# A change to a kernel

A Trainium2 kernel in raw Bass. Each change is traced through the code before it is run; then its result is given, and at the end why.

## The inputs

From the reference program:

~~~python
kernel_name = 'mk_gnn_preln_d4_gnn_r32_2ae8ce'
~~~

The reference program's inputs, by name, type and shape:

~~~text
x: float32 [3125, 128]
src: int32 [53125]
dst: int32 [53125]
edge_weight: float32 [53125]
L0_gnn_W: float32 [128, 128]
L0_gnn_b: float32 [128]
L1_gnn_fw1: float32 [5, 32, 128]
L1_gnn_fb1: float32 [5, 128]
L1_gnn_fw2: float32 [5, 128, 128]
L1_gnn_fb2: float32 [5, 128]
L1_gnn_lin1_w: float32 [5, 128, 128]
L1_gnn_lin2_w: float32 [5, 128, 128]
L1_gnn_lin2_b: float32 [5, 128]
L1_gnn_ln_g: float32 [5, 128]
L1_gnn_ln_b: float32 [5, 128]
L2_gnn_gate_w: float32 [1, 256]
L2_gnn_gate_b: float32 [1]
L3_gnn_W: float32 [128, 128]
L3_gnn_b: float32 [128]
~~~

## The kernel

This version passes the check below. Parts that the changes do not touch are left out, as marked.

~~~python
from contextlib import ExitStack
import math
import concourse.bass as bass
from concourse import mybir
F32 = mybir.dt.float32
I32 = mybir.dt.int32
BF16 = mybir.dt.bfloat16
ALU = mybir.AluOpType
ACT = mybir.ActivationFunctionType
AX = mybir.AxisListType.X
P = 128
N_NODES = 3125
N_EDGES = 53125
D = 128
DEPTH = 5
RADIAL = 32
CUTOFF = 5.0
EPS = 1e-5
# ... lines 19 to 28 stand in the diff
TILES = -(-N_NODES // P)
SIZES = (3, 6, 6, 6, 4)
FIRST = tuple(sum(SIZES[:b]) for b in range(len(SIZES)))
BATCHES = len(SIZES)
assert sum(SIZES) == TILES and max(SIZES) * P <= 2 * 512
NPAD = TILES * P
TAIL = N_NODES - (TILES - 1) * P
MAX_PASSES = -(-N_NODES // WIN)
POOL_MEANS = (2, 3, 4)
POOL_BATCHES = (3, 4)
ROW2 = D + 4
def build(nc, a, out):
    ctx = ExitStack()
    with ctx:
        def sb(name, shape, dt=F32):
            return ctx.enter_context(nc.sbuf_tensor(name, shape, dt))
        def pb(name):
            return ctx.enter_context(nc.psum_tensor(name, [P, 2 * 512], F32))
# ... lines 47 to 52 stand in the diff
        ones_bf = sb("ones_bf", [P, P], BF16)
# ... lines 54 to 56 left out
        win = sb("win", [P, WIN])
        pass_i = sb("pass_i", [P, MAX_PASSES], I32)
# ... lines 59 to 65 stand in the diff
        c_t = sb("c_t", [P, GROUPS * CH])
        turns_i = sb("turns_i", [P, GROUPS * CH], I32)
        dst0 = sb("dst0", [P, GROUPS * CH])
        dst_rel = sb("dst_rel", [P, GROUPS * CH])
# ... lines 70 to 75 left out
        base_i = sb("base_i", [P, GROUPS], I32)
        span_max = sb("span_max", [P, 1])
# ... lines 78 to 103 stand in the diff
        mv = sb("mv", [P, TILES, 2])
# ... lines 105 to 111 left out
        w3T = sb("w3T", [P, D])
# ... lines 113 to 119 stand in the diff
        nfb1_l = sb("nfb1_l", [P, 1])
        fw2 = sb("fw2", [P, DEPTH, D])
        fb2 = sb("fb2", [P, DEPTH, D])
# ... lines 123 to 129 left out
        row_b = sb("row_b", [P, DEPTH, D])
        row_b_l = sb("row_b_l", [P, D])
        gate_w = sb("gate_w", [P, 2])
        gate_wb = sb("gate_wb", [P, P])
        gate_b = sb("gate_b", [P, 1])
# ... lines 135 to 142 stand in the diff
        x_loaded = [sem(f"x_loaded{b}") for b in range(BATCHES)]
# ... lines 144 to 151 left out
        windows_ps = sem("windows_ps")
# ... lines 153 to 164 stand in the diff
        sum_full = sem("sum_full")
        sum_free = sem("sum_free")
        gate_in = sem("gate_in")
        gate_full = sem("gate_full")
        filter_ready = sem("filter_ready")
# ... lines 170 to 180 stand in the diff
        mean_full = sem("mean_full")
# ... lines 182 to 203 left out
        score_full = sem("score_full")
# ... lines 205 to 212 stand in the diff
            return row.unsqueeze(1).broadcast_to([P, n, D])
# ... lines 214 to 230 left out
            def own(ins):
                ins.then_inc(done, 1)
                eng.wait_ge(done, 1)
                eng.sem_inc(done, -1)
# ... lines 235 to 289 left out
        with nc.Block() as block:
            @block.sync
            def _(sp):
                def load(dst, src, done=edges_loaded):
                    sp.dma_start(dst, src).then_inc(done, 16)
                full = (GROUPS - 1) * GROUP
                sp.wait_ge(pads_set, 1)
# ... lines 297 to 305 left out
                load(dst_row[GROUPS - 1:GROUPS, LAST:GROUP],
                     a["dst"][N_EDGES - (GROUP - LAST):N_EDGES].rearrange("(a e) -> a e", a=1))
# ... lines 308 to 322 stand in the diff
                load_weight(lin1[:, :, :], a["L1_gnn_lin1_w"].rearrange("l k d -> k l d"))
                load_weight(lin2[:, :, :], a["L1_gnn_lin2_w"].rearrange("l k d -> k l d"))
                for dst, src in ((fb2, "fb2"), (lb2, "lin2_b"), (ln_g, "ln_g"), (ln_b, "ln_b")):
                    load_weight(dst[:, :, :], a["L1_gnn_" + src].partition_broadcast(P))
                load_weight(ln_gT[:, :], a["L1_gnn_ln_g"].rearrange("l d -> d l"), turned=True)
# ... lines 328 to 335 stand in the diff
                for b in range(BATCHES):
# ... lines 337 to 347 left out
            def _(pool):
# ... lines 349 to 354 left out
                pool.affine_select(out=ident[:, :], in_=ident[:, :], compare_op=ALU.not_equal, fill=1.0,
                                   base=0, pattern=[[-1, P]], channel_multiplier=1).then_inc(consts_made, 1)
# ... lines 357 to 364 left out
            def _(dve):
# ... lines 366 to 369 left out
                dve.memset(w_e[:, :], 0.0).then_inc(pads_set, 1)
                dve.memset(ones[:, :], 1.0)
# ... lines 372 to 379 stand in the diff
                dve.tensor_copy(win[:, :], win_i[:, :])
# ... lines 381 to 386 left out
                    centring_ready(dve, b)
# ... lines 388 to 395 stand in the diff
                dve.tensor_copy(least_b[:, :], least[:, 0:1].broadcast_to([GROUPS, P]))
                dve.tensor_copy(span_b[:, :], most[:, 0:1].broadcast_to([GROUPS, P])).then_inc(spans_spread, 1)
# ... lines 398 to 405 left out
                dve.tensor_tensor(dst0_g, dst0_g, base0[:, :].unsqueeze(2).broadcast_to([P, GROUPS, CH]), ALU.subtract)
        with nc.Block() as block:
# ... lines 408 to 417 stand in the diff
                    n = SIZES[b] if b < BATCHES - 1 else SIZES[b] - 1
                    sp.dma_start(out[FIRST[b] * P:(FIRST[b] + n) * P, :].rearrange("(t p) d -> p t d", p=P),
                                 x[:, FIRST[b]:FIRST[b] + n, :]).then_inc(stored, 16)
                sp.dma_start(out[(TILES - 1) * P:N_NODES, :], x[0:TAIL, TILES - 1, :]).then_inc(stored, 16)
                sp.wait_ge(stored, 16 * (BATCHES + 1))
            @block.gpsimd
            def _(pool):
                n_pass = pool.value_load(passes_i[0:1, 0:1], min_val=1, max_val=MAX_PASSES)
                own = own_of(pool, pool_own)
                def gather(tab, width):
# ... lines 428 to 442 stand in the diff
                    for b in POOL_MEANS:
                        pool.tensor_tensor(pos[:, nodes(b)], agg[:, nodes(b)], deg[:, nodes(b)], ALU.mult).then_inc(mean_full, 1)
                gather(table, D)
                with pool.Fori(0, DEPTH - 1):
                    gather(table, D)
                    means()
                    for b in POOL_BATCHES:
# ... lines 450 to 452 left out
                        pool.tensor_tensor(part, part, over_tiles(row_b_l[:, :], SIZES[b]), ALU.add).then_inc(tab_full_pool, 1)
                gather(table, D)
                means()
                for b in range(BATCHES):
                    pool.wait_ge(normed, 1)
                    pool.sem_inc(normed, -1)
                    pool.tensor_tensor(tiles(y, b), tiles(y, b), over_tiles(ln_g[:, DEPTH - 1, :], SIZES[b]), ALU.mult).then_inc(gained, 1)
# ... lines 460 to 462 left out
            def _(pe):
                n_pass = pe.value_load(passes_i[0:1, 0:1], min_val=1, max_val=MAX_PASSES)
                def prepare_weights():
                    pe.wait_ge(loaded, 16 * N_LOADS)
                    pe.transpose(pA[:, 0:P], w0[:, :], ident[:, :])
                    pe.transpose(pB[:, 0:P], w3[:, :], ident[:, :]).then_inc(w_turned, 1)
                    pe.wait_ge(w_taken, 1)
                    pe.sem_inc(w_taken, -1)
                    for l in range(DEPTH):
                        pe.matmul(pA[:, l * D:(l + 1) * D], fb1_ln2[:, l, :], fw2[:, l, :], start=True, stop=True)
                        last = pe.matmul(pB[:, l * D:(l + 1) * D], neg_ln2[:, :], lin2[:, l, :], start=True, stop=True)
                    last.then_inc(sums_ps, 1)
                    pe.wait_ge(fold_in, 1)
                    pe.sem_inc(fold_in, -1)
                    for l in range(1, DEPTH):
# ... lines 478 to 535 stand in the diff
                            pe.wait_ge(ready, 1)
# ... lines 537 to 541 left out
                        for k in range(SIZES[b]):
                            to, at = ps[:, k * D:(k + 1) * D], agg[:, tile_nodes(b, k)]
                            mm = pe.transpose(to, at, ident[:, :]) if weights is None else \
                                pe.matmul(to, at, weights, start=True, stop=True)
                        mm.then_inc(lin_full, 1)
# ... lines 547 to 613 left out
                def source_scores(b):
# ... lines 615 to 620 left out
                    mm.then_inc(col_full, 1)
# ... lines 622 to 624 left out
                for b in range(BATCHES):
# ... lines 626 to 630 left out
                    for at in range(0, n, 512):
                        mm = pe.matmul(ps[:, at:min(at + 512, n)], gate_wb[:, :], yT[:, at:min(at + 512, n)],
                                       start=True, stop=True)
# ... lines 634 to 640 stand in the diff
                plain_edges()
# ... lines 642 to 645 left out
            def _(act):
                n_pass = act.value_load(passes_i[0:1, 0:1], min_val=1, max_val=MAX_PASSES)
                def own(ins):
                    ins.then_inc(act_own, 1)
# ... lines 650 to 673 stand in the diff
                    act.activation(dst, dst, ACT.Ln, bias=1.0).then_inc(full, 1)
                def turned(b, ps):
                    act.wait_ge(yT_ps, 1)
                    act.sem_inc(yT_ps, -1)
                    act.activation(node_work[:, nodes(b)], ps[:, 0:SIZES[b] * P], ACT.Copy).then_inc(yT_full, 1)
                def next_table(maps):
# ... lines 680 to 701 left out
                    if maps:
                        act.wait_ge(rstd_full, 1)
                        act.sem_inc(rstd_full, -1)
                        for b in POOL_BATCHES:
                            for k, t in enumerate(tiles_in(b)):
                                ins = act.activation(table_rows[:, t, 0:D], table_rows[:, t, 0:D], ACT.Copy,
                                                     scale=rstd[:, t:t + 1])
                            ins.then_inc(scaled, 1)
                    for b in range(BATCHES):
# ... lines 711 to 713 left out
                        else:
                            act.wait_ge(tab_full, 1)
# ... lines 716 to 732 stand in the diff
                guess_power(act, pos[:, :], deg[:, 0:NPAD], -1.0)
                with act.Fori(0, DEPTH - 1):
# ... lines 735 to 737 left out
                for b in range(BATCHES):
# ... lines 739 to 741 left out
                    act.activation(node_work[:, nodes(b)], node_work[:, nodes(b)], ACT.Ln, bias=1.0).then_inc(log_full, 1)
# ... lines 743 to 745 left out
                for b in range(BATCHES):
# ... lines 747 to 749 left out
                    ins.then_inc(normed, 1)
# ... lines 751 to 762 left out
                for b in range(BATCHES):
                    act.wait_ge(rows_full, 1)
                    act.sem_inc(rows_full, -1)
                    own(act.activation(score[:, nodes(b)], rows_ps[b % 2][:, 0:SIZES[b] * P], ACT.Copy))
# ... lines 767 to 777 stand in the diff
# ... lines 778 to 780 left out
            def _(dve):
                n_pass = dve.value_load(passes_i[0:1, 0:1], min_val=1, max_val=MAX_PASSES)
                def own(ins):
# ... lines 784 to 792 stand in the diff
                    dve.sem_inc(angle_full, 1)
                    dve.wait_ge(loaded, 16 * N_LOADS)
# ... lines 795 to 801 left out
                    dve.tensor_copy(w3T[:, :], pB[:, 0:P]).then_inc(w_taken, 1)
# ... lines 803 to 831 left out
                def next_pass():
# ... lines 833 to 945 stand in the diff
                    return tile[:, :].unsqueeze(2).broadcast_to([P, TILES, D])
# ... lines 947 to 961 left out
                for b in range(BATCHES):
                    part = tiles(table_rows, b)[:, :, 0:D]
                    dve.tensor_tensor(part, part, per_tile(rstd[:, cols(b)]), ALU.mult).then_inc(tab_full, 1)
# ... lines 965 to 1056 left out
                for b in range(BATCHES):
                    part = tiles(table_rows, b)
# ... lines 1059 to 1061 left out
                    dve.tensor_scalar(part[:, :, D:D + 1], rows_ps[b % 2][:, 0:SIZES[b]].unsqueeze(2), gate_b[:, 0:1], None,
                                      ALU.add).then_inc(tab_full, 1)
# ... lines 1064 to 1070 stand in the diff
                    for k, t in enumerate(tiles_in(b)):
                        ins = dve.scalar_tensor_tensor(x[:, t, :], turned_ps[b % 2][:, k * D:(k + 1) * D], dcol[:, t:t + 1],
# ... lines 1073 to 1106 left out
~~~

## The check

Each version is built for the chip and then run in the instruction-level simulator with its race detector on. The run must end, and the outputs must be finite and agree with the reference within bounds. A version can fail by a data race, a semaphore race, a deadlock, NaN or inf, wrong values, a read of memory that it has not written, or a refusal by the build. The simulator fills memory that was never written with NaN and refuses most reads of bytes that still belong to an earlier tile.

## Change 1, to the kernel above

~~~diff
--- before.py
+++ after.py
@@ -19,10 +19,12 @@
 LN2 = math.log(2.0)
 CH = 8
 GROUP = CH * P
-Q = 4
 GROUPS = -(-N_EDGES // GROUP)
-TURNS = GROUPS // Q
-assert GROUPS == TURNS * Q
+PAIRS = GROUPS // 2
+assert GROUPS == 2 * PAIRS
+HALF = CH // 2
+RING = 10
+BASIS_RING = 4
 LAST = N_EDGES - (GROUPS - 1) * GROUP
 LAST_P, LAST_J = LAST // CH, LAST % CH
 WIN = 80
@@ -47,6 +49,7 @@
         def sem(name):
             return ctx.enter_context(nc.semaphore(name))
         table = nc.dram_tensor("table", [NPAD, D], F32, kind="Internal").ap()
+        basis_d = nc.dram_tensor("basis_d", [P, PAIRS, 512], F32, kind="Internal").ap()
         table2 = nc.dram_tensor("table2", [NPAD, ROW2], F32, kind="Internal").ap()
         ident = sb("ident", [P, P])
         ones = sb("ones", [P, P])
@@ -59,7 +62,7 @@
         pass_at = sb("pass_at", [P, MAX_PASSES])
         offset_i = sb("offset_i", [P, 1], I32)
         neg_offset = sb("neg_offset", [P, 1])
-        src_i = sb("src_i", [P, (GROUPS + Q) * CH], I32)
+        src_i = sb("src_i", [P, GROUPS * CH], I32)
         dst_i = sb("dst_i", [P, GROUPS * CH], I32)
         w_e = sb("w_e", [P, GROUPS * CH])
         c_e = sb("c_e", [P, GROUPS * CH])
@@ -78,26 +81,25 @@
         pass_hit = sb("pass_hit", [P, MAX_PASSES])
         passes_f = sb("passes_f", [P, 1])
         passes_i = sb("passes_i", [P, 1], I32)
-        basis = sb("basis", [P, TURNS * GROUP])
-        staged_src = sb("staged_src", [P, Q, CH], I32)
-        rows = sb("rows", [P, Q, CH, ROW2])
+        basis = sb("basis", [P, BASIS_RING, 512])
+        staged_src = sb("staged_src", [P, RING, CH], I32)
+        rows = sb("rows", [P, RING, CH, ROW2])
         table_rows = rows[:, :, :, :].rearrange("p q j w -> p (q j) w")
         onehot = sb("onehot", [P, 2, CH, WIN], BF16)
         scatter = sb("scatter", [P, 2, CH, WIN])
-        gate = sb("gate", [P, CH, WIN])
-        work = sb("work", [P, 4, 2, 512])
-        slog = work[:, 0, :, :]
-        hidden = work[:, 1, :, :]
-        filt = work[:, 2, :, :]
-        msg = work[:, 3, :, :]
-        node_work = work[:, :, :, :].rearrange("p a h e -> p (a h e)")
-        pos = sb("pos", [P, NPAD])
+        gate = sb("gate", [P, 2, CH, WIN])
+        hidden = sb("hidden", [P, 4, 512])
+        msg = sb("msg", [P, 4, 2, 512])
+        raw = msg
+        node_work = msg[:, :, :, :].rearrange("p a h e -> p (a h e)")
+        pos_wide = sb("pos", [P, NPAD + WIN])
+        pos = pos_wide[:, 0:NPAD]
         x = sb("x", [P, TILES, D])
         y = sb("y", [P, TILES, D])
         agg = sb("agg", [P, NPAD + WIN])
         deg = sb("deg", [P, NPAD + WIN])
         dst_row = agg[0:GROUPS, 0:GROUP].bitcast(I32)
-        score = basis[:, 0:NPAD + WIN]
+        score = pos_wide[:, :]
         deg_col = sb("deg_col", [P, TILES])
         dcol = sb("dcol", [P, TILES])
         stats = sb("stats", [P, TILES, 6])
@@ -113,7 +115,7 @@
         b0 = sb("b0", [P, D])
         b3 = sb("b3", [P, D])
         fw1 = sb("fw1", [P, DEPTH, D])
-        fw1_q = sb("fw1_q", [P, Q, D])
+        fw1_l = sb("fw1_l", [P, D])
         fb1 = sb("fb1", [P, DEPTH])
         fb1_l = sb("fb1_l", [P, 1])
         nfb1 = sb("nfb1", [P, DEPTH])
@@ -135,8 +137,10 @@
         fb1_ln2, lnb_wide, glin = (pos[:, n * DEPTH * D:(n + 1) * DEPTH * D].rearrange("p (l d) -> p l d", d=D)
                                    for n in range(3))
         pA, pB, pC, pD = pb("pA"), pb("pB"), pb("pC"), pb("pD")
-        sum_ps = (pC[:, 0:WIN], pC[:, 512:512 + WIN])
-        deg_sum_ps = (pD[:, 0:WIN], pD[:, 512:512 + WIN])
+        hid_ps = (pA[:, 0:512], pA[:, 512:1024], pB[:, 0:512], pB[:, 512:1024])
+        filt_ps = (pC[:, 0:512], pC[:, 512:1024])
+        sum_ps = (pD[:, 0:WIN], pD[:, 512:512 + WIN])
+        deg_sum_ps = (pC[:, 0:WIN], pC[:, 512:512 + WIN])
         turned_ps = (pA, pB)
         rows_ps = (pC, pD)
         edges_loaded = sem("edges_loaded")
@@ -153,12 +157,14 @@
         w_turned = sem("w_turned")
         w_taken = sem("w_taken")
         sums_ps = sem("sums_ps")
-        basis_w = sem("basis_w")
+        raw_in = [sem(f"raw_in{n}") for n in range(4)]
+        basis_out = [sem(f"basis_out{n}") for n in range(BASIS_RING)]
+        basis_in = [sem(f"basis_in{n}") for n in range(BASIS_RING)]
         angle_full = sem("angle_full")
         sine_full = sem("sine_full")
-        gathers = [sem(f"gathers{q}") for q in range(Q)]
-        gathered = [sem(f"gathered{q}") for q in range(Q)]
-        staged = [sem(f"staged{q}") for q in range(Q)]
+        gathers = [sem(f"gathers{s}") for s in range(RING)]
+        gathered = [sem(f"gathered{s}") for s in range(RING)]
+        staged = [sem(f"staged{s}") for s in range(RING)]
         table_dma = sem("table_dma")
         table_ready = sem("table_ready")
         scatter_full = sem("scatter_full")
@@ -170,11 +176,12 @@
         bias_ready = sem("bias_ready")
         deg_full = sem("deg_full")
         deg_ps = sem("deg_ps")
-        hid_full = [sem(f"hid_full{h}") for h in range(2)]
-        slog_full = [sem(f"slog_full{h}") for h in range(2)]
-        ssp_full = [sem(f"ssp_full{h}") for h in range(2)]
-        filt_full = [sem(f"filt_full{h}") for h in range(2)]
-        msg_full = [sem(f"msg_full{h}") for h in range(2)]
+        hid_full = [sem(f"hid_full{n}") for n in range(4)]
+        slog_full = sem("slog_full")
+        ssp_full = sem("ssp_full")
+        filt_full = sem("filt_full")
+        filt_free = sem("filt_free")
+        msg_full = sem("msg_full")
         agg_whole = sem("agg_whole")
         stats_made = sem("stats_made")
         abs_full = sem("abs_full")
@@ -205,8 +212,12 @@
         tab_full = sem("tab_full")
         x_done = sem("x_done")
         stored = sem("stored")
-        def per_chunk(tile, at):
-            return tile[:, bass.ds(at, CH)].unsqueeze(2).broadcast_to([P, CH, WIN])
+        def strip(g, h):
+            return 2 * h + g % 2
+        def msg_of(g, h):
+            return msg[:, g % 4, h, :]
+        def per_chunk(tile, g):
+            return tile[:, g * CH:(g + 1) * CH].unsqueeze(2).broadcast_to([P, CH, WIN])
         def over_chunks(row):
             return row.unsqueeze(1).broadcast_to([P, CH, WIN])
         def over_tiles(row, n):
@@ -308,15 +319,13 @@
                 edges(dst_i, a["dst"])
                 edges(src_i, a["src"])
                 edges(w_e, a["edge_weight"])
-                load(src_i[:, GROUPS * CH:(GROUPS + Q) * CH].rearrange("p (g j) -> p g j", j=CH),
-                     a["src"][0:Q * GROUP].rearrange("(g p j) -> p g j", p=P, j=CH))
                 def load_weight(dst, src, turned=False):
                     sp.dma_start(dst, src, allow_slow_non_contiguous=turned).then_inc(loaded, 16)
                 load_weight(w0[:, :], a["L0_gnn_W"])
                 load_weight(w3[:, :], a["L3_gnn_W"])
                 load_weight(b0[:, :], a["L0_gnn_b"].partition_broadcast(P))
                 load_weight(b3[:, :], a["L3_gnn_b"].partition_broadcast(P))
-                for q in range(Q):
+                for q in range(4):
                     load_weight(fw1[q * RADIAL:(q + 1) * RADIAL, :, :], a["L1_gnn_fw1"].rearrange("l r d -> r l d"))
                 load_weight(fb1[:, :], a["L1_gnn_fb1"].rearrange("l d -> d l"), turned=True)
                 load_weight(fw2[:, :, :], a["L1_gnn_fw2"].rearrange("l k d -> k l d"))
@@ -328,8 +337,8 @@
                 load_weight(ln_bT[:, :], a["L1_gnn_ln_b"].rearrange("l d -> d l"), turned=True)
                 load_weight(gate_w[:, :], a["L2_gnn_gate_w"].rearrange("a (s d) -> d (a s)", d=D), turned=True)
                 load_weight(gate_b[:, :], a["L2_gnn_gate_b"].partition_broadcast(P))
-            N_EDGE_LOADS = 3 + 9 + 1
-            N_LOADS = 4 + Q + 4 + 4 + 4
+            N_EDGE_LOADS = 3 + 9
+            N_LOADS = 4 + 4 + 4 + 4 + 4
             @block.scalar
             def _(act):
                 act.wait_ge(x_pad_set, 1)
@@ -372,8 +381,6 @@
                 dve.memset(ones_bf[:, :], 1.0)
                 dve.memset(neg_ln2[:, :], -LN2)
                 dve.memset(one_dth[:, :], 1.0 / D)
-                dve.memset(fw1_q[:, :, :], 0.0)
-                dve.memset(basis[(Q - 1) * RADIAL:P, (TURNS - 1) * GROUP + LAST:TURNS * GROUP], 0.0)
                 dve.memset(deg[:, :], 0.0)
                 dve.memset(rows[:, :, :, D:ROW2], 0.0)
                 dve.wait_ge(consts_made, 1)
@@ -388,8 +395,8 @@
                 deviations(dve)
                 scaled_table(dve)
                 dve.wait_ge(edges_loaded, 16 * N_EDGE_LOADS)
-                for q in range(Q):
-                    dve.tensor_copy(staged_src[:, q, :], src_i[:, q * CH:(q + 1) * CH])
+                for s in range(RING):
+                    dve.tensor_copy(staged_src[:, s, :], src_i[:, s * CH:(s + 1) * CH])
                 dve.tensor_reduce(least[:, :], dst_row[:, :], AX, ALU.min)
                 own(dve.tensor_reduce(most[:, :], dst_row[:, :], AX, ALU.max))
                 own(dve.tensor_tensor(most[:, :], most[:, :], least[:, :], ALU.subtract))
@@ -408,10 +415,12 @@
             @block.sync
             def _(sp):
                 n_pass = sp.value_load(passes_i[0:1, 0:1], min_val=1, max_val=MAX_PASSES)
-                with sp.Fori(0, n_pass * ((DEPTH + 3) * TURNS)) as n:
-                    for q in range(Q):
-                        sp.wait_ge(gathers[q], n * (CH * 16) + CH * 16)
-                        sp.sem_inc(gathered[q], 1)
+                with sp.Fori(0, n_pass * (DEPTH + 3)) as n:
+                    for g in range(GROUPS):
+                        s = g % RING
+                        uses = len(range(s, GROUPS, RING))
+                        sp.wait_ge(gathers[s], n * (uses * CH * 16) + (g // RING + 1) * CH * 16)
+                        sp.sem_inc(gathered[s], 1)
                 for b in range(BATCHES):
                     sp.wait_ge(x_done, 1)
                     sp.sem_inc(x_done, -1)
@@ -428,15 +437,15 @@
                     pool.wait_ge(table_ready, 1)
                     pool.sem_inc(table_ready, -1)
                     with pool.Fori(0, n_pass):
-                        with pool.Fori(0, TURNS):
-                            for q in range(Q):
-                                pool.wait_ge(staged[q], 1)
-                                pool.sem_inc(staged[q], -1)
-                                for j in range(CH):
-                                    pool.indirect_dma_start(
-                                        out=rows[:, q, j, 0:width], out_offset=None, in_=tab[:, :],
-                                        in_offset=bass.IndirectOffsetOnAxis(ap=staged_src[:, q, j:j + 1], axis=0),
-                                    ).then_inc(gathers[q], 16)
+                        for g in range(GROUPS):
+                            s = g % RING
+                            pool.wait_ge(staged[s], 1)
+                            pool.sem_inc(staged[s], -1)
+                            for j in range(CH):
+                                pool.indirect_dma_start(
+                                    out=rows[:, s, j, 0:width], out_offset=None, in_=tab[:, :],
+                                    in_offset=bass.IndirectOffsetOnAxis(ap=staged_src[:, s, j:j + 1], axis=0),
+                                ).then_inc(gathers[s], 16)
                 def means():
                     pool.wait_ge(agg_whole, 1)
                     pool.sem_inc(agg_whole, -1)
@@ -478,58 +487,64 @@
                         pe.matmul(pA[:, l * D:(l + 1) * D], lnb_wide[:, l, :], lin1[:, l, :], start=True, stop=True)
                         last = pe.matmul(pB[:, l * D:(l + 1) * D], one_dth[:, :], glin[:, l, :], start=True, stop=True)
                     last.then_inc(fold_ps, 1)
-                def plain_edges(degrees=False):
+                def plain_edges(degrees=False, wait_rows=True):
                     with pe.Fori(0, n_pass):
-                        with pe.Fori(0, TURNS):
-                            for q in range(Q):
-                                pe.wait_ge(scatter_full, 1)
-                                pe.sem_inc(scatter_full, -1)
-                                pe.wait_ge(sum_free, 1)
-                                pe.sem_inc(sum_free, -1)
-                                if degrees:
-                                    for j in range(CH):
-                                        pe.matmul(deg_sum_ps[q % 2], ones_bf[:, :], onehot[:, q % 2, j, :],
-                                                  start=(j == 0), stop=(j == CH - 1))
+                        for g in range(GROUPS):
+                            pe.wait_ge(scatter_full, 1)
+                            pe.sem_inc(scatter_full, -1)
+                            pe.wait_ge(sum_free, 1)
+                            pe.sem_inc(sum_free, -1)
+                            if degrees:
                                 for j in range(CH):
-                                    mm = pe.matmul(sum_ps[q % 2], rows[:, q, j, 0:D], scatter[:, q % 2, j, :],
-                                                   start=(j == 0), stop=(j == CH - 1))
-                                mm.then_inc(sum_full, 1)
-                def hidden_units(i, q, h):
-                    pe.matmul(pA[:, h * 512:(h + 1) * 512], fw1_q[:, q, :],
-                              basis[:, bass.ds(i * GROUP + h, 512, 2)], start=True, stop=True).then_inc(hid_full[h], 1)
-                def conv_turn(l, i, last):
-                    for q in range(Q):
-                        for h in range(2):
-                            pe.wait_ge(ssp_full[h], 1)
-                            pe.sem_inc(ssp_full[h], -1)
-                            for c in range(CH // 2):
-                                mm = pe.matmul(pB[:, h * 512 + c * D:h * 512 + (c + 1) * D],
-                                               hidden[:, h, c:512:CH // 2], fw2[:, l, :], start=True, stop=True)
-                            mm.then_inc(filt_full[h], 1)
-                            if q < Q - 1:
-                                hidden_units(i, q + 1, h)
-                            elif not last:
-                                hidden_units(i + 1, 0, h)
-                        pe.wait_ge(scatter_full, 1)
-                        pe.sem_inc(scatter_full, -1)
-                        pe.wait_ge(sum_free, 1)
-                        pe.sem_inc(sum_free, -1)
-                        for h in range(2):
-                            pe.wait_ge(msg_full[h], 1)
-                            pe.sem_inc(msg_full[h], -1)
-                            for c in range(CH // 2):
-                                mm = pe.matmul(sum_ps[q % 2], msg[:, h, c * D:(c + 1) * D], scatter[:, q % 2, 2 * c + h, :],
-                                               start=(h == 0 and c == 0), stop=(h == 1 and c == CH // 2 - 1))
-                        mm.then_inc(sum_full, 1)
+                                    pe.matmul(deg_sum_ps[g % 2], ones_bf[:, :], onehot[:, g % 2, j, :],
+                                              start=(j == 0), stop=(j == CH - 1))
+                            if wait_rows:
+                                pe.wait_ge(gathered[g % RING], 1)
+                                pe.sem_inc(gathered[g % RING], -1)
+                            for j in range(CH):
+                                mm = pe.matmul(sum_ps[g % 2], rows[:, g % RING, j, 0:D], scatter[:, g % 2, j, :],
+                                               start=(j == 0), stop=(j == CH - 1))
+                            mm.then_inc(sum_full, 1)
+                def hidden_units(t):
+                    pe.wait_ge(basis_in[t % BASIS_RING], 16)
+                    pe.sem_inc(basis_in[t % BASIS_RING], -16)
+                    for n in (0, 2, 1, 3):
+                        at = slice(n * RADIAL, (n + 1) * RADIAL)
+                        pe.matmul(hid_ps[n], fw1_l[at, :], basis[at, t % BASIS_RING, :], start=True, stop=True)\
+                          .then_inc(hid_full[n], 1)
+                def filters(l, g):
+                    for h in range(2):
+                        pe.wait_ge(ssp_full, 1)
+                        pe.sem_inc(ssp_full, -1)
+                        pe.wait_ge(filt_free, 1)
+                        pe.sem_inc(filt_free, -1)
+                        for c in range(HALF):
+                            mm = pe.matmul(filt_ps[h][:, c * D:(c + 1) * D],
+                                           hidden[:, strip(g, h), c * P:(c + 1) * P], fw2[:, l, :], start=True, stop=True)
+                        mm.then_inc(filt_full, 1)
                 def conv_edges(l):
                     pe.wait_ge(filter_ready, 1)
                     pe.sem_inc(filter_ready, -1)
                     with pe.Fori(0, n_pass):
-                        for h in range(2):
-                            hidden_units(0, 0, h)
-                        with pe.Fori(0, TURNS - 1) as i:
-                            conv_turn(l, i, last=False)
-                        conv_turn(l, TURNS - 1, last=True)
+                        hidden_units(0)
+                        filters(l, 0)
+                        for g in range(GROUPS):
+                            if g + 1 < GROUPS:
+                                filters(l, g + 1)
+                                if g % 2 == 0 and g // 2 + 1 < PAIRS:
+                                    hidden_units(g // 2 + 1)
+                            pe.wait_ge(scatter_full, 1)
+                            pe.sem_inc(scatter_full, -1)
+                            pe.wait_ge(sum_free, 1)
+                            pe.sem_inc(sum_free, -1)
+                            for h in range(2):
+                                pe.wait_ge(msg_full, 1)
+                                pe.sem_inc(msg_full, -1)
+                                for c in range(HALF):
+                                    mm = pe.matmul(sum_ps[g % 2], msg_of(g, h)[:, c * D:(c + 1) * D],
+                                                   scatter[:, g % 2, HALF * h + c, :],
+                                                   start=(h == 0 and c == 0), stop=(h == 1 and c == HALF - 1))
+                            mm.then_inc(sum_full, 1)
                 def linear(weights, ready=None):
                     for b in range(BATCHES):
                         if ready is not None:
@@ -634,7 +649,7 @@
                     mm.then_inc(rows_full, 1)
                 pe.wait_ge(rows_free, 2)
                 pe.sem_inc(rows_free, -2)
-                plain_edges()
+                plain_edges(wait_rows=False)
                 linear(None)
                 pe.wait_ge(lin_free, 2)
                 pe.sem_inc(lin_free, -2)
@@ -650,24 +665,43 @@
                     act.wait_ge(act_own, 1)
                     act.sem_inc(act_own, -1)
                 def basis_of_edges():
-                    for q in range(Q):
-                        n = TURNS if q < Q - 1 else TURNS - 1
-                        act.dma_start(
-                            basis[q * RADIAL:(q + 1) * RADIAL, 0:n * GROUP].rearrange("r (i e) -> r i e", e=GROUP),
-                            a["edge_weight"][0:(GROUPS - 1) * GROUP]
-                            .rearrange("(i s e) -> i s e", s=1, e=GROUP)[q:(n - 1) * Q + q + 1:Q, 0, :]
-                            .partition_broadcast(RADIAL)).then_inc(basis_w, 16)
-                    act.dma_start(basis[(Q - 1) * RADIAL:P, (TURNS - 1) * GROUP:(TURNS - 1) * GROUP + LAST],
-                                  a["edge_weight"][(GROUPS - 1) * GROUP:N_EDGES].partition_broadcast(RADIAL))\
-                       .then_inc(basis_w, 16)
                     act.wait_ge(angle_full, 1)
                     act.sem_inc(angle_full, -1)
                     act.activation(c_t[:, :], c_e[:, :], ACT.Sin, scale=math.pi / (2 * CUTOFF)).then_inc(sine_full, 1)
                     act.preload_act_table_set("natural_log_exp_and_others")
-                    act.wait_ge(basis_w, 16 * (Q + 1))
-                    own(act.activation(basis[:, :], basis[:, :], ACT.Square, bias=neg_offset[:, 0:1]))
                     step = CUTOFF / (RADIAL - 1)
-                    own(act.activation(basis[:, :], basis[:, :], ACT.Exp, scale=-0.5 / (step * step)))
+                    def load_widths(t):
+                        for h in range(2):
+                            for g in (2 * t, 2 * t + 1):
+                                n = GROUP if g < GROUPS - 1 else LAST
+                                at = strip(g, h) * RADIAL
+                                act.dma_start(raw[at:at + RADIAL, t % 4, :, :].rearrange("r h e -> r (h e)")[:, 0:n],
+                                              a["edge_weight"][g * GROUP:g * GROUP + n].partition_broadcast(RADIAL))\
+                                   .then_inc(raw_in[t % 4], 16)
+                    for t in range(4):
+                        load_widths(t)
+                    for t in range(PAIRS):
+                        n = t % 4
+                        widths = raw[:, n, :, :].rearrange("r h e -> r (h e)")
+                        act.wait_ge(raw_in[n], 64)
+                        act.sem_inc(raw_in[n], -64)
+                        own(act.activation(widths, widths, ACT.Square, bias=neg_offset[:, 0:1]))
+                        if t >= BASIS_RING:
+                            act.wait_ge(basis_out[n], 16)
+                            act.sem_inc(basis_out[n], -16)
+                        for h in range(2):
+                            at = slice(h * 2 * RADIAL, (h + 1) * 2 * RADIAL)
+                            ins = act.activation(
+                                basis[at, n, :].rearrange("r (j p) -> r j p", p=P),
+                                widths[at, :].rearrange("r (p j) -> r j p", j=CH)[:, h * HALF:(h + 1) * HALF, :],
+                                ACT.Exp, scale=-0.5 / (step * step))
+                        own(ins)
+                        if t + 4 < PAIRS:
+                            load_widths(t + 4)
+                        act.dma_start(basis_d[:, t, :], basis[:, n, :]).then_inc(basis_out[n], 16)
+                    for n in range(BASIS_RING):
+                        act.wait_ge(basis_out[n], 16)
+                        act.sem_inc(basis_out[n], -16)
                 def softplus_log(dst, arg, full, **bias):
                     own(act.activation(dst, arg, ACT.Abs, **bias))
                     own(act.activation(dst, dst, ACT.Exp, scale=-1.0))
@@ -716,17 +750,21 @@
                             act.sem_inc(tab_full, -1)
                         write_table(act, table, D, b)
                     table_written(act)
+                def load_basis(t):
+                    act.dma_start(basis[:, t % BASIS_RING, :], basis_d[:, t, :]).then_inc(basis_in[t % BASIS_RING], 16)
                 def conv_edges():
                     act.wait_ge(bias_ready, 1)
                     act.sem_inc(bias_ready, -1)
                     with act.Fori(0, n_pass):
-                        with act.Fori(0, TURNS):
-                            for q in range(Q):
-                                for h in range(2):
-                                    act.wait_ge(hid_full[h], 1)
-                                    act.sem_inc(hid_full[h], -1)
-                                    softplus_log(slog[:, h, :], pA[:, h * 512:(h + 1) * 512], slog_full[h],
-                                                 bias=fb1_l[:, 0:1])
+                        for t in range(BASIS_RING):
+                            load_basis(t)
+                        for t in range(PAIRS):
+                            for n in (0, 2, 1, 3):
+                                act.wait_ge(hid_full[n], 1)
+                                act.sem_inc(hid_full[n], -1)
+                                if n == 3 and t + BASIS_RING < PAIRS:
+                                    load_basis(t + BASIS_RING)
+                                softplus_log(hidden[:, n, :], hid_ps[n], slog_full, bias=fb1_l[:, 0:1])
                 basis_of_edges()
                 next_table(maps=False)
                 guess_power(act, dcol[:, :], deg_col[:, :], -0.5)
@@ -767,11 +805,10 @@
                     act.sem_inc(rows_free, 1)
                 act.sem_inc(score_full, 1)
                 with act.Fori(0, n_pass):
-                    with act.Fori(0, TURNS):
-                        for q in range(Q):
-                            act.wait_ge(gate_in, 1)
-                            act.sem_inc(gate_in, -1)
-                            act.activation(gate[:, :, :], gate[:, :, :], ACT.Tanh).then_inc(gate_full, 1)
+                    for g in range(GROUPS):
+                        act.wait_ge(gate_in, 1)
+                        act.sem_inc(gate_in, -1)
+                        act.activation(gate[:, g % 2, :, :], gate[:, g % 2, :, :], ACT.Tanh).then_inc(gate_full, 1)
                 act.preload_act_table_set("natural_log_exp_and_others")
                 for b in range(BATCHES):
                     centre_relu(act, table_rows, b, centred)
@@ -784,9 +821,10 @@
                     ins.then_inc(dve_own, 1)
                     dve.wait_ge(dve_own, 1)
                     dve.sem_inc(dve_own, -1)
-                for q in range(Q):
-                    dve.sem_inc(staged[q], 1)
+                for s in range(RING):
+                    dve.sem_inc(staged[s], 1)
                 dve.sem_inc(sum_free, 2)
+                dve.sem_inc(filt_free, 2)
                 def prepare_weights():
                     own(dve.tensor_scalar(turns_i[:, :], w_e[:, :], 1.0 / (2 * CUTOFF), None, ALU.mult))
                     own(dve.scalar_tensor_tensor(c_e[:, :], turns_i[:, :], -2 * CUTOFF, w_e[:, :], ALU.mult, ALU.add))
@@ -833,113 +871,115 @@
                     dve.tensor_scalar(dst_rel[:, :], dst_rel[:, :], -float(WIN), None, ALU.add)
                     own(dve.tensor_scalar(base_f[:, :], base_f[:, :], float(WIN), float(NPAD), ALU.add, ALU.min))
                     own(dve.tensor_copy(base_i[:, :], base_f[:, :]))
-                def window_start(i, q):
-                    return dve.value_load(base_i[0:1, bass.ds(i * Q + q, 1)], min_val=0, max_val=NPAD)
-                def match(dst, at):
-                    return dve.tensor_tensor(dst, over_chunks(win[:, :]), per_chunk(dst_rel, at), ALU.is_equal)
-                def add_sums(i, q, base, degrees=False):
+                def window_start(g):
+                    return dve.value_load(base_i[0:1, g:g + 1], min_val=0, max_val=NPAD)
+                def match(dst, g):
+                    return dve.tensor_tensor(dst, over_chunks(win[:, :]), per_chunk(dst_rel, g), ALU.is_equal)
+                def weighted(g, weights):
+                    own(match(onehot[:, g % 2, :, :], g))
+                    return dve.tensor_tensor(scatter[:, g % 2, :, :], onehot[:, g % 2, :, :], per_chunk(weights, g), ALU.mult)
+                def stage(g):
+                    s = g % RING
+                    n = g + RING if g + RING < GROUPS else s
+                    dve.tensor_copy(staged_src[:, s, :], src_i[:, n * CH:(n + 1) * CH]).then_inc(staged[s], 1)
+                def rows_in(g):
+                    dve.wait_ge(gathered[g % RING], 1)
+                    dve.sem_inc(gathered[g % RING], -1)
+                def add_sums(g, degrees=False, rows_read=False):
                     dve.wait_ge(sum_full, 1)
                     dve.sem_inc(sum_full, -1)
-                    dve.tensor_copy(staged_src[:, q, :], src_i[:, bass.ds(i * (Q * CH) + (Q + q) * CH, CH)])\
-                       .then_inc(staged[q], 1)
+                    if rows_read:
+                        stage(g)
+                    base = window_start(g)
                     if degrees:
-                        dve.tensor_tensor(deg[:, bass.ds(base, WIN)], deg[:, bass.ds(base, WIN)], deg_sum_ps[q % 2], ALU.add)
-                    own(dve.tensor_tensor(agg[:, bass.ds(base, WIN)], agg[:, bass.ds(base, WIN)], sum_ps[q % 2], ALU.add))
+                        dve.tensor_tensor(deg[:, bass.ds(base, WIN)], deg[:, bass.ds(base, WIN)], deg_sum_ps[g % 2], ALU.add)
+                    own(dve.tensor_tensor(agg[:, bass.ds(base, WIN)], agg[:, bass.ds(base, WIN)], sum_ps[g % 2], ALU.add))
                     dve.sem_inc(sum_free, 1)
                 def last_sum():
                     dve.wait_ge(sum_free, 2)
                 def plain_edges(kind):
-                    def begin(i, q):
-                        at = i * (Q * CH) + q * CH
-                        pair, factors = onehot[:, q % 2, :, :], per_chunk(w_e, at)
-                        dve.wait_ge(gathered[q], 1)
-                        dve.sem_inc(gathered[q], -1)
+                    def build(g):
                         if kind == "count":
-                            match(scatter[:, q % 2, :, :], at).then_inc(scatter_full, 1)
-                        elif kind == "weight":
-                            own(match(pair, at))
-                            dve.tensor_tensor(scatter[:, q % 2, :, :], pair, factors, ALU.mult).then_inc(scatter_full, 1)
+                            match(scatter[:, g % 2, :, :], g).then_inc(scatter_full, 1)
                         else:
-                            dve.tensor_tensor(gate[:, :, :], over_chunks(score[:, bass.ds(window_start(i, q), WIN)]),
-                                              rows[:, q, :, D:D + 1].broadcast_to([P, CH, WIN]), ALU.add)\
+                            weighted(g, w_e).then_inc(scatter_full, 1)
+                    with dve.Fori(0, n_pass):
+                        build(0)
+                        build(1)
+                        for g in range(GROUPS):
+                            add_sums(g, degrees=(kind == "weight"), rows_read=True)
+                            if g + 2 < GROUPS:
+                                build(g + 2)
+                        next_pass()
+                    last_sum()
+                def gated_edges():
+                    with dve.Fori(0, n_pass):
+                        weighted(0, w_e)
+                        for g in range(GROUPS):
+                            s, now = g % RING, gate[:, g % 2, :, :]
+                            base = window_start(g)
+                            rows_in(g)
+                            dve.tensor_tensor(now, over_chunks(score[:, bass.ds(base, WIN)]),
+                                              rows[:, s, :, D:D + 1].broadcast_to([P, CH, WIN]), ALU.add)\
                                .then_inc(gate_in, 1)
-                            own(match(pair, at))
-                            own(dve.tensor_tensor(scatter[:, q % 2, :, :], pair, factors, ALU.mult))
-                    def finish(q):
-                        if kind == "gate":
+                            if g >= 1:
+                                add_sums(g - 1, rows_read=True)
+                            if g + 1 < GROUPS:
+                                own(weighted(g + 1, w_e))
                             dve.wait_ge(gate_full, 1)
                             dve.sem_inc(gate_full, -1)
-                            part = scatter[:, q % 2, :, :]
-                            own(dve.tensor_tensor(part, part, gate[:, :, :], ALU.mult))
-                            dve.sem_inc(scatter_full, 1)
-                    def turn(i, last):
-                        for q in range(Q):
-                            if q < Q - 1:
-                                begin(i, q + 1)
-                            elif not last:
-                                begin(i + 1, 0)
-                            add_sums(i, q, window_start(i, q), degrees=(kind == "weight"))
-                            if not (last and q == Q - 1):
-                                finish((q + 1) % Q)
-                    with dve.Fori(0, n_pass):
-                        begin(0, 0)
-                        finish(0)
-                        with dve.Fori(0, TURNS - 1) as i:
-                            turn(i, last=False)
-                        turn(TURNS - 1, last=True)
+                            part = scatter[:, g % 2, :, :]
+                            dve.tensor_tensor(part, part, now, ALU.mult).then_inc(scatter_full, 1)
+                        add_sums(GROUPS - 1, rows_read=True)
                         next_pass()
                     last_sum()
-                def softplus_rest(h):
-                    dve.wait_ge(slog_full[h], 1)
-                    dve.sem_inc(slog_full[h], -1)
-                    dve.scalar_tensor_tensor(hidden[:, h, :], pA[:, h * 512:(h + 1) * 512], nfb1_l[:, 0:1],
-                                             slog[:, h, :], ALU.max, ALU.add).then_inc(ssp_full[h], 1)
-                def conv_scatter(i, q):
-                    at = i * (Q * CH) + q * CH
-                    own(match(onehot[:, q % 2, :, :], at))
-                    dve.tensor_tensor(scatter[:, q % 2, :, :], onehot[:, q % 2, :, :], per_chunk(c_e, at), ALU.mult)\
-                       .then_inc(scatter_full, 1)
-                def conv_turn(l, i, last):
-                    for q in range(Q):
-                        for h in range(2):
-                            dve.wait_ge(filt_full[h], 1)
-                            dve.sem_inc(filt_full[h], -1)
-                            ins = dve.tensor_tensor(
-                                filt[:, h, :].rearrange("p (c d) -> p c d", d=D),
-                                pB[:, h * 512:(h + 1) * 512].rearrange("p (c d) -> p c d", d=D),
-                                over_tiles(fb2[:, l, :], CH // 2), ALU.add)
-                        own(ins)
-                        dve.wait_ge(gathered[q], 1)
-                        dve.sem_inc(gathered[q], -1)
-                        for h in range(2):
-                            dve.tensor_tensor(msg[:, h, :].rearrange("p (c d) -> p c d", d=D),
-                                              filt[:, h, :].rearrange("p (c d) -> p c d", d=D),
-                                              rows[:, q, h:CH:2, 0:D], ALU.mult).then_inc(msg_full[h], 1)
-                        if not (last and q == Q - 1):
-                            for h in range(2):
-                                softplus_rest(h)
-                            if q < Q - 1:
-                                conv_scatter(i, q + 1)
-                            else:
-                                conv_scatter(i + 1, 0)
-                        add_sums(i, q, window_start(i, q))
+                def softplus_rest(g):
+                    for h in range(2):
+                        n = strip(g, h)
+                        dve.wait_ge(slog_full, 1)
+                        dve.sem_inc(slog_full, -1)
+                        dve.scalar_tensor_tensor(hidden[:, n, :], hid_ps[n], nfb1_l[:, 0:1], hidden[:, n, :],
+                                                 ALU.max, ALU.add).then_inc(ssp_full, 1)
+                def take_filters(l, g):
+                    for h in range(2):
+                        dve.wait_ge(filt_full, 1)
+                        dve.sem_inc(filt_full, -1)
+                        dve.tensor_tensor(msg_of(g, h).rearrange("p (c d) -> p c d", d=D),
+                                          filt_ps[h].rearrange("p (c d) -> p c d", d=D),
+                                          over_tiles(fb2[:, l, :], HALF), ALU.add).then_inc(filt_free, 1)
+                def messages(g):
+                    for h in range(2):
+                        part = msg_of(g, h).rearrange("p (c d) -> p c d", d=D)
+                        dve.tensor_tensor(part, part, rows[:, g % RING, h * HALF:(h + 1) * HALF, 0:D], ALU.mult)\
+                           .then_inc(msg_full, 1)
                 def conv_edges(l, last):
-                    for q in range(Q):
-                        dve.tensor_copy(fw1_q[q * RADIAL:(q + 1) * RADIAL, q, :], fw1[q * RADIAL:(q + 1) * RADIAL, l, :])
+                    dve.tensor_copy(fw1_l[:, :], fw1[:, l, :])
                     dve.tensor_copy(nfb1_l[:, :], nfb1[:, bass.ds(l, 1)]).then_inc(filter_ready, 1)
                     own(dve.tensor_copy(fb1_l[:, :], fb1[:, bass.ds(l, 1)]))
                     dve.sem_inc(bias_ready, 1)
                     start_sums()
-                    if not last:
-                        dve.wait_ge(gathered[0], 1)
-                        own(dve.tensor_copy(row_b_l[:, :], row_b[:, l + 1, :]))
                     with dve.Fori(0, n_pass):
-                        for h in range(2):
-                            softplus_rest(h)
-                        conv_scatter(0, 0)
-                        with dve.Fori(0, TURNS - 1) as i:
-                            conv_turn(l, i, last=False)
-                        conv_turn(l, TURNS - 1, last=True)
+                        softplus_rest(0)
+                        softplus_rest(1)
+                        take_filters(l, 0)
+                        own(weighted(0, c_e))
+                        dve.sem_inc(scatter_full, 1)
+                        for g in range(GROUPS):
+                            rows_in(g)
+                            messages(g)
+                            stage(g)
+                            if g == 0 and not last:
+                                dve.tensor_copy(row_b_l[:, :], row_b[:, l + 1, :])
+                            if g + 1 < GROUPS:
+                                take_filters(l, g + 1)
+                            if g >= 1:
+                                add_sums(g - 1)
+                            if g + 2 < GROUPS:
+                                softplus_rest(g + 2)
+                            if g + 1 < GROUPS:
+                                own(weighted(g + 1, c_e))
+                                dve.sem_inc(scatter_full, 1)
+                        add_sums(GROUPS - 1)
                         next_pass()
                     last_sum()
                 def over_nodes(tile):
@@ -1064,7 +1104,7 @@
                 start_sums()
                 dve.wait_ge(score_full, 1)
                 dve.sem_inc(score_full, -1)
-                plain_edges("gate")
+                gated_edges()
                 for b in range(BATCHES):
                     dve.wait_ge(lin_full, 1)
                     dve.sem_inc(lin_full, -1)
~~~

### Trace

1. Hunks in order.
- Constants: PAIRS, HALF, RING=10 and BASIS_RING=4 replace Q and TURNS.
- `basis_d` appears in DRAM. `src_i` loses its tail. `basis` shrinks to [P,4,512]. `staged_src` and `rows` get ten slots, `gate` gets two.
- `work` splits into `hidden` (four strips) and `msg` (also `raw` and `node_work`). `pos` becomes a slice of `pos_wide`, and `score` moves there from `basis`. `fw1_l` replaces `fw1_q`.
- PSUM: hid_ps is pA/pB (four banks), filt_ps is pC, sum_ps is pD, deg_sum_ps is pC.
- Semaphores: raw_in, basis_out, basis_in, filt_free, hid_full by strip, single slog/ssp/filt/msg_full, and ten each of gathers/gathered/staged.
- Loads: 12 edge loads. Memsets of fw1_q and the basis tail go.
- SP, Pool, PE, ACT and DVE edge loops are unrolled over 52 groups. `wait_rows` appears on PE, and DVE gets `gated_edges`.

2. Sizes. GROUPS = ceil(53125/1024) = 52, PAIRS = 26, LAST = 53125-52224 = 901. SBUF per partition: basis 53248 to 8192, rows 16896 to 42240, gate +2560, hidden plus msg +8192, pos +320, fw1 -1536. With the small staged/src changes the net is roughly 10 KB less, so space is no concern.

3. Do the ring counts match? Slots 0 and 1 have 6 uses, the others 5. SP waits for `n * (uses * CH * 16) + (g // RING + 1) * CH * 16`: slot 0 at g=0 is 128, at g=50 is 768, and next trip 896. A further gather into slot s needs `staged[s]`, which comes only after `gathered[s]` is consumed, so later DMAs cannot fill the count early. `stage(g)` for g=42..51 stages n=s, which is each slot's first group of the next pass. 52 are staged and 52 taken, plus the initial ten.

4. Who consumes `gathered`? Plain: PE, with `wait_rows`. Conv: `rows_in` on DVE. Gated: `rows_in` on DVE and `wait_rows=False` on PE, whose row read follows scatter_full, sent after `rows_in`. One consumer in each phase.

5. Can `stage(g)` in conv release rows that `messages(g)` still reads? The staged increment rides on a later DVE instruction, and the Trainium skill page on PSUM calls the VectorE queue strict FIFO. Queue order alone says nothing of data visibility, but the release needs only the earlier DVE reads to be over. The old code released fw1_q through `nfb1_l ... then_inc(filter_ready)` in the same form, and that order is one the checker accepted. The offsets are free too, as `rows_in` waited for the DMA.

6. Basis creation. Strip(g,h)=2h+g%2, so partitions 0-63 serve h=0 and 64-127 serve h=1. `"r (p j) -> r j p"` with the half slice gives [64,4,128] in and out. Column c*128+p is edge p*8+h*4+c. `filters` puts it on partition p, block c; `messages` uses row h*HALF+c and scatter uses HALF*h+c. The layouts agree.

7. Raw slots: four DMAs give 64, ACT waits 64 and subtracts. `own(ins)` follows Exp before `load_widths(t + 4)` and before the store. From t=4, `basis_out[n]` gates overwriting. After t=25 each of the four stores is awaited, so `basis_d` has landed before conv.

8. Are the 123 tail columns NaN now that the memset is gone? Pair 25 uses raw slot 1; its tail keeps pair 21's squares, finite. Squared again and put through Exp with a negative scale they stay finite. The pad edges are excluded by lines left out here, and the old memset did not by itself zero their filters.

9. Basis reload. `load_basis(t + 4)` follows the wait on hid_full[3]. PE issues strips 0,2,1,3 and the TensorE page states matmuls complete in program order, so all four reads are over. basis_in rises to 16, PE subtracts it, and the next load to the slot comes later still.

10. Row tiles: K=32 at partitions 0, 64, 32, 96 with outputs in four different banks, so two row tiles never share a bank. Each output is 512 fp32, one bank.

11. Conv, first trip. DVE: softplus 0 and 1, take 0, weighted 0. PE: hidden 0, filters 0, filters 1, hidden 1. Filters 1 needs softplus 1 and `filt_free`: 2 at the start, spent by group 0, renewed by take 0. DVE g=0 sends messages 0, takes filters 1, then softplus 2, for which hidden 1 is already possible. No cycle. At g=2, PE does filters 3 (softplus 3 came at DVE g=1), then hidden 2, and DVE softplus 4 follows. At g=50 filters 51 runs and no pair 26 is asked for; at g=51 only messages and sums remain.

12. Could hidden(t+1) overwrite PSUM or SBUF in use? Both groups' ssp_full were taken before it, hence ACT and DVE reads of hid_ps are finished. PE's filter reads precede hid_full, so ACT may rewrite `hidden`.

13. `msg` slot g%4: take(g+1) reuses the slot of g-3, whose sum was added long before. Is the take-to-messages read on DVE fenced? `own(weighted(...))` sits between them each time, also before messages(0).

14. Scatter parity: weighted(g+1) follows add_sums(g-1) in conv and gated; build(g+2) follows add_sums(g) in plain. In gated, weighted(0) lacks an own, but the own calls on weighted(1) come before the multiply. Gate slots alternate, and ACT handed slot g-2 back before.

15. Banks: degree sums in pC finish through `last_sum`, then `filter_ready` admits filters into pC. Each filter bank is given back by DVE through filt_free before PE rewrites it.

16. `row_b_l` moved inside the pass after `rows_in(0)`. Pool read the old value before issuing those gathers; the repeat in another pass writes the same bytes.

17. Does `score` read unwritten columns? Printed ACT lines write only nodes(b), columns 0-3199; 3200-3279 were old basis bytes and are now unwritten by any printed line. A window reaches them only if base exceeds 3120. With destinations in order, group 51 holds 901 edges at about 17 per node, about 53 nodes, so base is near 3072 and the window ends near 3152. A full group spans about 60 nodes, under WIN=80, so one pass is enough. With a second pass the read would reach those columns. The ordering of the drawn edges is not printed; the design of WIN points to sorted ones.

18. `raw` aliases node_work. Printed ACT uses of node_work follow `basis_of_edges` in order; DVE uses before that, if any, are in lines left out. `pos` holds folded weights early and scores only at the end. The many value_load calls (52 per unrolled loop) lean on register reuse in the builder, which the Trainium skill does not say.

19. Weighing: no printed line shows a failure. The riskiest new access is `score[:, bass.ds(base, WIN)]` over `pos_wide`, closed if the windows stay below 3200, as step 17 estimates for one pass. The next is `messages` followed by `stage`, closed by the DVE-ordered staged increment. The forecast is a pass.

Verdict before the run: it passes the check (chance of passing: 77 in 100).

### Result

The version passed the check. It also gave the right result on a Trainium2 chip.

## Why change 1 passed

A near version failed with a data race:

~~~text
RaceCondition: Single-core race (core 0)
READ(msg) without proper synchronization with prior op WRITE(msg) which is DVE instruction #481, but this READ is only synchronized with DVE instructions through #480.
Prior Instruction I-18832 : DVE TensorTensor out=[dt.float32@msg_set:[[4096, 128], [1, 512]]] in=[dt.float32@pC_set:[[1024, 128], [1, 512]], dt.float32@fb2_set:R[DVE_tmp_18833][[640, 128], [0, 4], [1, 128]]] op=AluOpType.add  update:S[filt_free]++1
Current Instruction I-18840 : DVE TensorTensor out=[dt.float32@msg_set:[[4096, 128], [1, 512]]] in=[dt.float32@msg_set:[[4096, 128], [1, 512]], dt.float32@rows_set:[[10560, 128], [132, 4], [1, 128]]] op=AluOpType.mult  update:S[msg_full]++1
~~~

From that version to this one:

~~~diff
--- before.py
+++ after.py
@@ -962,7 +962,7 @@
                         softplus_rest(0)
                         softplus_rest(1)
+                        take_filters(l, 0)
                         own(weighted(0, c_e))
                         dve.sem_inc(scatter_full, 1)
-                        take_filters(l, 0)
                         for g in range(GROUPS):
                             rows_in(g)
~~~

The break that the near version shows is in the new `conv_edges` on DVE. `take_filters(l, g)` writes filters into `msg`, and `messages(g)` reads and overwrites the same strip, both on DVE. The rule comes from a skill page and the message alike: queue order on VectorE does not make a read after a write safe, so a semaphore wait that covers the write, or an explicit drain, is needed.

For group 0 that wait is `own(weighted(0, c_e))`, issued after `take_filters(l, 0)`. For later groups `own(weighted(g + 1, c_e))` follows `take_filters(l, g + 1)`.

The near version called `take_filters(l, 0)` after that `own`. Only `rows_in(0)` then stood before `messages(0)`, and it waits for the gather, not for DVE. The message says this: the write I-18832 is DVE #481, the multiply I-18840 is synchronized only through #480. #480 is likely the last multiply of `weighted(0, c_e)`, and the pair likely the h = 0 halves. Moving the call up puts both filter writes under the existing wait.

Harm on a chip from the near order is not run. One other DVE instruction stands between each write and its read, and the skill page measured that one intervening DVE op removes the stale read.

The trace in hindsight. The forecast was right. Step 13 decided it: it asked about the take-to-messages read and closed it with `own(weighted(...))`, "also before messages(0)", exactly the wait missing in the near version. Step 19 ranked `score` and `stage` as riskier and did not name this pair.

Step 18 is false in "52 per unrolled loop": the gated loop calls `window_start(g)` and again inside `add_sums`, so 104; plain and conv have 52.

Step 5 leaned partly on old code being accepted. Steps 8 and 18 rested on left-out lines, and step 17 on those and a guess about edge order. The result settles that, for the check's inputs, no unwritten `score` column did harm and the builder took the many `value_load` calls. It does not settle other edge orders.

To carry over. When a DVE loop is software-pipelined in raw Bass, find for each same-engine write and later read the wait that covers the write, such as one on the increment of that write or of a later DVE compute instruction, or an explicit drain, and check the prologue apart from the steady loop; here the wait on the gather does not cover it.
